# A change to a kernel

A Trainium2 kernel in raw Bass. Each change is traced through the code before it is run; then its result is given, and at the end why.

## The inputs

From the reference program:

~~~python
kernel_name = 'mk_decoder_preln_d4_seqx_r8_b63dd3'
~~~

The reference program's inputs, by name, type and shape:

~~~text
x: float32 [8, 128, 128]
ctx_1024: float32 [8, 128, 128]
mask_Bx1xSxS2_ik1: int32 [8, 1, 128, 128]
L0_attn_Wi: float32 [128, 128]
L0_attn_Wf: float32 [128, 128]
L0_attn_Wg: float32 [128, 128]
L0_attn_Wo: float32 [128, 128]
L0_attn_ni: float32 [128]
L0_attn_nf: float32 [128]
L0_attn_ng: float32 [128]
L0_attn_no: float32 [128]
L0_attn_nout: float32 [128]
L0_xattn_Wq: float32 [128, 128]
L0_xattn_Wk: float32 [128, 128]
L0_xattn_Wv: float32 [128, 128]
L0_xattn_Wo: float32 [128, 128]
L0_xattn_q_norm_w: float32 [8]
L0_xattn_k_norm_w: float32 [8]
L0_ffn_Wg: float32 [128, 8]
L0_ffn_bg: float32 [8]
L0_ffn_We: float32 [8, 128, 128]
L0_ffn_be: float32 [8, 128]
L1_attn_WQ: float32 [128, 128]
L1_attn_WK: float32 [128, 128]
L1_attn_WV: float32 [128, 128]
L1_attn_WO: float32 [128, 128]
L1_xattn_Wq: float32 [128, 128]
L1_xattn_bq: float32 [128]
L1_xattn_Wkv: float32 [128, 256]
L1_xattn_bkv: float32 [256]
L1_xattn_Wo: float32 [128, 128]
L1_xattn_bo: float32 [128]
L1_ffn_Wg: float32 [128, 6]
L1_ffn_bg: float32 [6]
L1_ffn_W1: float32 [6, 128, 256]
L1_ffn_b1: float32 [6, 256]
L1_ffn_W2: float32 [6, 256, 128]
L1_ffn_b2: float32 [6, 128]
L2_attn_Wq: float32 [128, 128]
L2_attn_Wk: float32 [128, 128]
L2_attn_Wv: float32 [128, 128]
L2_attn_Wo: float32 [128, 128]
L2_attn_omega: float32 [128, 64]
L2_attn_W1: float32 [128, 512]
L2_attn_b1: float32 [512]
L2_attn_W2: float32 [512, 128]
L2_attn_b2: float32 [128]
L2_attn_gamma: float32 [128]
L2_attn_beta: float32 [128]
L2_xattn_Wq: float32 [128, 128]
L2_xattn_bq: float32 [128]
L2_xattn_Wk: float32 [128, 128]
L2_xattn_bk: float32 [128]
L2_xattn_Wv: float32 [128, 128]
L2_xattn_bv: float32 [128]
L2_xattn_Wo: float32 [128, 128]
L2_xattn_bo: float32 [128]
L2_ffn_gate_w: float32 [16, 128]
L2_ffn_w_gate: float32 [16, 128, 64]
L2_ffn_w_up: float32 [16, 128, 64]
L2_ffn_w_down: float32 [16, 64, 128]
L2_ffn_sw_gate: float32 [128, 64]
L2_ffn_sw_up: float32 [128, 64]
L2_ffn_sw_down: float32 [64, 128]
L3_attn_W_KQV: float32 [384, 128]
L3_attn_W_O: float32 [128, 128]
L3_xattn_Wk: float32 [128, 128]
L3_xattn_Wv: float32 [128, 128]
L3_xattn_bv: float32 [128]
L3_xattn_Wq: float32 [128, 128]
L3_xattn_bq: float32 [128]
L3_xattn_Wo: float32 [128, 128]
L3_xattn_bo: float32 [128]
L3_ffn_routing_token: float32 [128]
L3_ffn_light_gamma: float32 [128]
L3_ffn_light_w1: float32 [128, 64]
L3_ffn_light_b1: float32 [64]
L3_ffn_light_w2: float32 [64, 128]
L3_ffn_light_b2: float32 [128]
L3_ffn_heavy_gamma: float32 [128]
L3_ffn_heavy_w1: float32 [128, 512]
L3_ffn_heavy_b1: float32 [512]
L3_ffn_heavy_w2: float32 [512, 128]
L3_ffn_heavy_b2: float32 [128]
~~~

## The kernel

This version passes the check below. Parts that the changes do not touch are left out, as marked.

~~~python
from contextlib import ExitStack
import numpy as np
import concourse.bass as bass
from concourse import mybir
F32 = mybir.dt.float32
BF16 = mybir.dt.bfloat16
I32 = mybir.dt.int32
ALU = mybir.AluOpType
ACT = mybir.ActivationFunctionType
AX = mybir.AxisListType
P = 128
B = 8
GB = 4
GROUPS = B // GB
W4 = GB * P
H = 16
HD = P // H
HG = 4
VW = 32
E0, E1, E2, K2 = 8, 6, 16, 8
HID1 = 256
HE2 = 64
MH, MD = 2, 64
MAGIC = 12582912.0
NEG = -1.0e30
LAYERS = ["pre", "L0a", "L0x", "L0f", "L1a", "L1x", "L1f", "L2a", "L2x", "L2f", "L3a", "L3x", "L3f"]
DESCENT = 50
ROUND = 6
PICKED = float(min(128 * 9 // 8, P))
STAGES = len(LAYERS) - 1
EVEN_FIRST = np.concatenate([np.arange(h * HD, (h + 1) * HD) for h in [*range(0, H, 2), *range(1, H, 2)]])
def weight_plan():
# ... lines 33 to 48 left out
ROWS = [("ni", P), ("nf", P), ("ng", P), ("nout", P), ("no", P), ("qn", HD), ("kn", HD), ("bg0", E0), ("bg1", E1),
        ("L1x_bv", P), ("L1x_bo", P), ("L2a_b2", P), ("L2x_bv", P), ("L2x_bo", P), ("L3x_bv", P), ("L3x_bo", P),
        ("L3f_lb2", P), ("L3f_hb2", P), ("L3f_rt", P)]
COLS = [("L1x_bq", 1), ("L1x_bk", 1), ("L2x_bq", 1), ("L2x_bk", 1), ("L3x_bq", 1), ("L1f_b1", 2 * E1),
        ("L2a_b1", 4), ("gamma", 1), ("beta", 1), ("L3f_lg", 1), ("L3f_lb1", 1), ("L3f_hg", 1), ("L3f_hb1", 4)]
CONSTS = [("ident", P), ("heads", HG), ("heads_x", HG), ("c0", HD), ("s0", HD), ("c3", HD), ("s3", HD), ("keepT", P), ("tri", E0 * E0), ("ident3", E2)]
BCONSTS = [("identb", P), ("causalb", P), ("alibi", H * P)]
def offsets(plan):
    at, out = 0, {}
    for name, n in plan:
        out[name] = (at, n)
        at += n
    return out, at
WPLAN = weight_plan()
WOFF, NW = offsets([x for v in WPLAN.values() for x in v])
ROFF, NR = offsets(ROWS)
COFF, NC = offsets(COLS)
KOFF, NK = offsets(CONSTS)
BOFF, NB = offsets(BCONSTS)
def weave(*programs):
    at = [next(p, None) for p in programs]
    while any(a is not None for a in at):
        i = min((a, i) for i, a in enumerate(at) if a is not None)[1]
        at[i] = next(programs[i], None)
def build(nc, x_d, ctx_d, mask_d, w_d, r_d, c_d, k_d, b_d, out_d, marks):
    stack = ExitStack()
    known = dict(marks)
    def sb(name, shape, dt=F32):
        return stack.enter_context(nc.sbuf_tensor(name, shape, dt))
# ... lines 78 to 102 left out
    class Tiles:
        def __init__(self, g):
            def own(name, shape, dt=F32):
                return sb(f"{name}{g}", shape, dt)
# ... lines 107 to 125 left out
            self.qT3 = qk[:, :].bitcast(BF16)[:, 0:3 * W4].rearrange("p (j n) -> p j n", j=3)
            self.ot = [v[:, :, :].rearrange("p b d -> p (b d)") for v in (self.td, self.tc, self.xn)] + [self.xnT[:, :]]
            self.KTm = own("KTm", [P, 2, HG, P])
            self.vaug = own("vaug", [P, GB, H, VW])
            self.vv = own("vv", [P, GB, MH, MD + 1])
            self.mx, self.rc = own("mx", [P, 2, H // 2]), own("rc", [P, H])
            self.rc3 = own("rc3", [P, GB - 1, H])
            self.co, self.coT = own("co", [P, GB, P]), own("coT", [P, W4])
            self.cin = self.co
            self.mask = self.coT[:, :].bitcast(I32).rearrange("p (b k) -> p b k", b=GB)
            self.dmask = own("dmask", [P, GB, P], BF16)
            self.lg, self.lgm = own("lg", [P, GB, E2]), own("lgm", [P, GB, E2])
            self.sel, self.gw = own("sel", [P, GB, E2]), own("gw", [P, GB, E2])
# ... lines 139 to 144 left out
    ps = stack.enter_context(nc.psum_tensor("ps", [P, 8 * 512], F32))
    def banks_of(g):
        def bank(i, n=1):
            return ps[:, (4 * g + i) * 512:(4 * g + i + n) * 512]
        return bank
    all_banks = ps[:, :].rearrange("p (b c) -> p b c", c=512)
    def pair(g, half):
        return all_banks[:, 4 * g + 2 * half:4 * g + 2 * half + 2, :]
    def heads_of(pr2):
        return pr2.rearrange("p i (j k) -> p i j k", j=HG)
    def w(name, rows=P):
        at, n = WOFF[name]
        return wt[0:rows, at:at + n]
    def row(name, rows=P):
        at, n = ROFF[name]
        return rowt[0:rows, at:at + n]
    def col(name, i=0, rows=P):
        return colt[0:rows, COFF[name][0] + i:COFF[name][0] + i + 1]
    def const(name):
        at, n = KOFF[name]
        return kt[:, at:at + n]
    def four(t):
        return t.rearrange("p (b d) -> p b d", b=GB)
    ident = const("ident")
    def bconst(name):
        at, n = BOFF[name]
        return bt[:, at:at + n]
    identb = bconst("identb")
    causalb = bconst("causalb")
    alibi = bconst("alibi").rearrange("p (h k) -> p h k", k=P)
    loaded = {n: stack.enter_context(nc.semaphore(f"loaded_{n}"))
              for n in list(WPLAN) + ["rows", "consts", "alibi", "x0", "x1", "ctx0", "ctx1", "mask0", "mask1"]}
    stored = stack.enter_context(nc.semaphore("stored"))
    descent = stack.enter_context(nc.semaphore("descent_step"))
    semaphores = {f"pre_{e}": stack.enter_context(nc.semaphore(f"pre_{e}")) for e in ("tensor", "vector", "gpsimd")}
    semaphores |= {f"{l}_{e}{g}": stack.enter_context(nc.semaphore(f"{l}_{e}{g}"))
                   for l in LAYERS[1:] for e in ("tensor", "vector", "scalar", "gpsimd") for g in range(GROUPS)}
    class Steps:
        def __init__(self, who, group=None):
            self.who, self.group, self.count = who, group, {}
        def begin(self, layer):
            self.layer = layer
            self.sem = f"{layer}_{self.who}" + ("" if self.group is None else str(self.group))
        def step(self, name=None):
            n = self.count[self.sem] = self.count.get(self.sem, 0) + 1
            if name is not None:
                marks[self.group, f"{self.layer}.{name}"] = (self.sem, n)
            return semaphores[self.sem], 1
        def at(self, name, group=None):
            g = None if name.startswith("pre.") else self.group if group is None else group
            sem, n = known.get((g, name), ("pre_vector", 1))
            return semaphores[sem], n
        def last(self, back=0):
            return semaphores[self.sem], self.count[self.sem] - back
    def beat(turn, k=0):
        return 30 + 10 * turn + k
    BEHIND = {"L0f": 5.5, "L1x": 4.5, "L1f": 10.5, "L2x": 4.5, "L2f": 5.5, "L3x": 4.5}
    def ahead(n, l, k):
        return n - 1, (35 + k / 10 if l == "L2x" else beat(2 * GB + 1, k))
    SCALES = {l: (float(P if l == "L2x" else HD) ** -0.5,) * 2 for l in ("L0x", "L1a", "L2x", "L3a")}
    SCALES["L1x"] = (float(HD) ** -0.5, 0.5)
    UNITS = 2 * GB
    HH = H // 2
    LEAD = 3
    LAST_BIAS = {"L1x": "L1x_bo", "L2a": "L2a_b2", "L2x": "L2x_bo", "L3x": "L3x_bo", "L3f": "L3f_lb2"}
    def keys_of(t, b):
        return t.KT[:, b * P:(b + 1) * P].unsqueeze(1).to_broadcast([P, HG, P])
    def own_head(l):
        return const("heads_x" if l == "L1x" else "heads").unsqueeze(2).to_broadcast([P, HG, P])
    block = stack.enter_context(nc.Block())
    @block.sync
    def _(sp):
        def load_weights(l):
            at = WOFF[WPLAN[l][0][0]][0]
            n = sum(c for _, c in WPLAN[l])
            sp.dma_start(wt[:, at:at + n], w_d[:, at:at + n]).then_inc(loaded[l], 16)
        sp.dma_start(tiles[0].x[:, :, :], x_d[0:GB, :, :].rearrange("b p d -> p b d")).then_inc(loaded["x0"], 16)
        sp.dma_start(tiles[1].x[:, :, :], x_d[GB:B, :, :].rearrange("b p d -> p b d")).then_inc(loaded["x1"], 16)
        sp.dma_start(rowt[:, :], r_d.to_broadcast([P, NR])).then_inc(loaded["rows"], 16)
        sp.dma_start(colt[:, :], c_d).then_inc(loaded["rows"], 16)
        load_weights("L0a")
        first = BOFF["alibi"][0]
# ... lines 227 to 242 left out
    def _(pool):
# ... lines 244 to 250 left out
        for t in tiles:
            pool.memset(t.vaug[:, :, :, :], 1.0).then_inc(*p.step("vaug"))
            pool.memset(t.vv[:, :, :, :], 1.0).then_inc(*p.step("vv"))
        pool.memset(rt_k[:, :], 1.0 / PICKED).then_inc(*p.step("rt_k"))
        pool.wait_ge(*p.last())
        def program(g):
            s, t = Steps("gpsimd", g), tiles[g]
            def rsqrt(out, src, name):
                pool.wait_ge(*s.at(f"{s.layer}.{name}"))
                pool.tensor_tensor(out, src, negh[:, :], ALU.pow).then_inc(*s.step(name + "_r"))
            def spread_keys(n, l):
                first = 0 if l in ("L1x", "L2x") else 1
                for b in range(first, GB):
                    if g == 0 and b == 0 and l in BEHIND:
                        yield ahead(n, l, 6)
                    else:
                        yield n, ((1 + b if first == 0 else 19) if b < 2 else beat(2 * (b - 2) + g))
                    if b == first:
                        pool.wait_ge(*s.at(f"{l}.KT"))
                        if l == "L0x":
                            for other in range(GROUPS):
                                pool.wait_ge(*s.at("L0x.qrot", other))
                        if first == 0:
                            pool.wait_ge(*s.at(f"{l}.xn"))
                    if b >= 2:
                        pool.wait_ge(*s.at(f"{l}.S{b - 2}"))
                    pool.tensor_tensor(t.KTm[:, b % 2, :, :], keys_of(t, b), own_head(l), ALU.mult).then_inc(*s.step(f"keys{b}"))
                    if b == 1:
                        yield from add_bias(n, 19, l)
            def add_bias(n, phase, l):
                if l in LAST_BIAS:
                    yield n, phase
                    pool.wait_ge(*s.at(f"{l}.xn"))
                    pool.tensor_tensor(t.x[:, :, :], t.x[:, :, :], row(LAST_BIAS[l]).unsqueeze(1).to_broadcast([P, GB, P]), ALU.add)\
                        .then_inc(*s.step("xb"))
# ... lines 286 to 317 left out
    def _(pe):
        def mm(out, lhsT, rhs, start=True, stop=True, **k):
            return pe.matmul(out, lhsT, rhs, start=start, stop=stop, **k)
# ... lines 321 to 323 left out
        def program(g):
            s, t, bank = Steps("tensor", g), tiles[g], banks_of(g)
            x, xn, xnT, ctxT, QT, KT, pr, PT, hid = t.x, t.xn, t.xnT, t.ctxT, t.QT, t.KT, t.pr, t.PT, t.hid
            def seq(bk, b):
                return bank(bk)[:, b * P:(b + 1) * P]
            def turn_rows(bk, src, name):
                for b in range(GB):
                    ins = pe.transpose(seq(bk, b), src[:, b, :], ident)
                ins.then_inc(*s.step(name))
            def project_rows(bk, srcT, weight, name):
                for b in range(GB):
                    ins = mm(seq(bk, b), srcT[:, b * P:(b + 1) * P], weight)
                ins.then_inc(*s.step(name))
            def filler(k, out):
                for _ in range(k):
                    mm(out, identb, identb.unsqueeze(1).to_broadcast([P, HG, P]))
            def filler_behind(name, k, out, group=None):
                pe.wait_ge(*s.at(name, group))
                filler(k, out)
            def project_cols(bk, srcT, weight, name):
                mm(bank(bk), weight, srcT[:, :]).then_inc(*s.step(name))
            def attend(n, l):
                def masked(b, r):
                    out = bank(r)
                    if l == "L1x":
                        mm(out, identb, alibi[:, HG * r:HG * r + HG, :], stop=False)
                    else:
                        mask = t.dmask[:, b, :] if l == "L2x" else causalb
                        mm(out, identb, mask.unsqueeze(1).to_broadcast([P, HG, P]), stop=False)
                def scores(b):
                    pe.wait_ge(*s.at(f"{l}.keys{b}"))
                    for i in range(GB):
                        r = 32 * i
                        ins = mm(bank(i), QT[r:r + 32, b * P:(b + 1) * P], t.KTm[r:r + 32, b % 2, :, :], start=False, tile_position=(r, 0))
                    ins.then_inc(*s.step(f"S{b}"))
                def turned(u):
                    pe.wait_ge(*s.at(f"{l}.sub{u}"))
                    for i in range(2):
                        for j in range(HG):
                            ins = pe.transpose(heads_of(pair(g, u % 2))[:, i, j, :], pr[:, (u % 2) * HH + HG * i + j, :], ident)
                        if i or u % 2:
                            ins.then_inc(*s.step(f"T{u}.{i}"))
                def weighted(u):
                    b, half = divmod(u, 2)
                    for j in range(HH):
                        if half and j == 0:
                            pe.wait_ge(*s.at(f"{l}.exp{u}.0"))
                        if j == half * HG:
                            pe.wait_ge(*s.at(f"{l}.exp{u}.1"))
                        at = 32 * (j % HG)
                        ins = mm(bank(2 * half)[at:at + 32, j // HG * P:(j // HG + 1) * P], t.vaug[:, b, HH * half + j, :], PT[:, half * HH + j, :],
                                 tile_position=(0, at))
                    ins.then_inc(*s.step(f"O{u}"))
                def back(b):
                    for i in range(GB):
                        ins = pe.transpose(seq((b + 1) % GB, i), t.ot[b][:, i * P:(i + 1) * P], ident)
                    ins.then_inc(*s.step(f"OR{b}"))
# ... lines 381 to 383 left out
                if l == "L2x":
                    pe.wait_ge(*s.at("L0a.dmask"))
                masked(0, 1)
                pe.wait_ge(*s.at(f"{l}.vaug"))
                masked(0, 2)
                if l in ("L1x", "L2x"):
                    yield n, (4.7 if g and l in BEHIND else 4)
                    pe.wait_ge(*s.at(f"{l}.xnT"))
                    project_cols(0, xnT, w(f"{l}_wq"), "q")
                masked(0, 3)
                yield n, (4.6 if g == 0 and l in BEHIND else 20)
                pe.wait_ge(*s.at(f"{l}.QT"))
                masked(0, 0)
                scores(0)
                for b in range(GB):
                    turn, more = 2 * b + g, b + 1 < GB
                    yield n, beat(turn - 1, 5)
                    turned(2 * b)
                    yield n, beat(turn, 0)
                    turned(2 * b + 1)
                    weighted(2 * b)
# ... lines 405 to 407 left out
                    if more:
                        masked(b + 1, 3)
                        pe.wait_ge(*s.at(f"{l}.OT{2 * b}"))
                        masked(b + 1, 0)
                        yield n, beat(turn, 6)
# ... lines 413 to 423 left out
            def out_proj(n, l, weight):
                yield n, (beat(2 * GB - 1, 8) if g == 0 else 130)
                if g == GROUPS - 1:
                    filler(8 if LAYERS[n + 2] in ("L0f", "L1f", "L2f") else 3, banks_of(0)(0))
                pe.wait_ge(*s.at(f"{l}.co{GB - 1}"))
                turn_rows(3 * g, t.co, "coTp")
                yield n, (beat(2 * GB + 1, 1) if g == 0 else 131)
                if g == GROUPS - 1:
                    filler(2, banks_of(0)(0))
                pe.wait_ge(*s.at(f"{l}.coT"))
                project_rows(3 - 3 * g, t.coT, weight, "y")
            def gates(bk, weight, n):
                for b in range(GB):
                    ins = mm(bank(bk)[:, b * n:(b + 1) * n], xnT[:, b * P:(b + 1) * P], weight)
                ins.then_inc(*s.step("lg"))
            def turn_keys():
                pe.wait_ge(*s.at("L0a.x"))
                pe.wait_ge(*s.at("L0x.krot"))
                turn_rows(1, t.td, "KTp")
            def turn_gates(n, l, k, phase):
                yield n, phase
                pe.wait_ge(*s.at(f"{l}.gw"))
                for b in range(GB):
                    ins = pe.transpose(bank(3)[0:k, b * P:(b + 1) * P], t.gw[:, b, 0:k], ident)
                ins.then_inc(*s.step("gwTp"))
            def gate_bias(n, l, k, bias, phase):
                yield n, phase
                pe.wait_ge(*s.at(f"{l}.gwT"))
                for b in range(GB):
                    ins = mm(seq(3, b), t.gwTT[0:k, b * P:(b + 1) * P], bias)
                ins.then_inc(*s.step("gb"))
# ... lines 455 to 589 left out
                    def hidden(e):
                        for c in range(2):
                            k = 2 * e + c
                            if k >= 2:
                                pe.wait_ge(*s.at(f"L1f.h{k - 2}"))
                            mm(bank(c), w("L1f_w1")[:, k * P:(k + 1) * P], xnT[:, :]).then_inc(*s.step(f"a{k}"))
# ... lines 596 to 614 left out
                    def features(m, b):
                        return bank(2 * m, 2)[:, MH * b * P:MH * (b + 1) * P]
# ... lines 617 to 672 left out
                    def gate_up(c):
                        if c:
                            pe.wait_ge(*s.at(f"L2f.mul{c - 1}"))
                        r = P if c < 8 else HE2
                        mm(bank(0)[0:r, :], w("L2f_wg")[:, c * P:(c + 1) * P] if c < 8 else w("L2f_sg"), xnT[:, :]).then_inc(*s.step(f"g{c}"))
                        mm(bank(1)[0:r, :], w("L2f_wu")[:, c * P:(c + 1) * P] if c < 8 else w("L2f_su"), xnT[:, :]).then_inc(*s.step(f"u{c}"))
# ... lines 679 to 778 left out
    def _(act):
# ... lines 780 to 783 left out
        def program(g):
            s, t, bank = Steps("scalar", g), tiles[g], banks_of(g)
            QT, KT, pr, PT, hid, tc = t.QT, t.KT, t.pr, t.PT, t.hid, t.tc
            def read(out, src, need, name):
                act.wait_ge(*s.at(f"{s.layer}.{need}"))
                act.activation(out, src, ACT.Copy).then_inc(*s.step(name))
            def rounded(k, name):
                act.wait_ge(*s.at(f"L0a.{name}_s"))
                for i in range(k - k // 3, k):
                    act.activation(t.ta[:, i, :], t.ta[:, i, :], ACT.Identity, scale=t.s12b[:, i:i + 1], bias=magic[:, 0:1]).then_inc(*s.step(name + "a"))
            def logarithm(m, need):
                part = slice(m * GB * H, (m + 1) * GB * H)
                act.wait_ge(*s.at(need))
                act.activation(t.y2[:, part], t.v2[:, part], ACT.Ln, bias=tiny[:, 0:1], scale=1.0 / HD).then_inc(*s.step("log"))
            def inverse_root(m, name):
                part = slice(m * GB * H, (m + 1) * GB * H)
                act.wait_ge(*s.last())
                act.activation(t.y2[:, part], t.y2[:, part], ACT.Exp, scale=-0.5).then_inc(*s.step(name))
            def values():
                act.wait_ge(*s.at(f"{s.layer}.v"))
                V = bank(2).rearrange("p (b h d) -> p b h d", b=GB, h=H)
                act.activation(t.vaug[:, :, :, 0:HD], V, ACT.Copy).then_inc(*s.step("vaug"))
            def attend(n, l):
                def exponentials(u):
                    half = u % 2
                    P2, T2 = PT[:, half * HH:(half + 1) * HH, :].rearrange("p (i j) k -> p i j k", i=2), heads_of(pair(g, half))
                    if u >= 2:
                        act.wait_ge(*s.at(f"{l}.O{u - 2}"))
                    if half == 0:
                        act.wait_ge(*s.at(f"{l}.T{u}.1"))
                        act.activation(P2, T2, ACT.Exp, scale=SCALES[l][half]).then_inc(*s.step(f"exp{u}.1"))
                    else:
                        for i in range(2):
                            act.wait_ge(*s.at(f"{l}.T{u}.{i}"))
                            act.activation(P2[:, i, :, :], T2[:, i, :, :], ACT.Exp, scale=SCALES[l][half]).then_inc(*s.step(f"exp{u}.{i}"))
                def weighted_out(u):
                    b, half = divmod(u, 2)
                    read(t.ot[b][:, 2 * half * P:2 * (half + 1) * P], bank(2 * half)[:, 0:2 * P], f"O{u}", f"OT{u}")
                for b in range(GB):
                    turn = 2 * b + g
                    yield n, beat(turn - 1, 5)
                    exponentials(2 * b)
                    yield n, beat(turn, 0)
                    exponentials(2 * b + 1)
                    weighted_out(2 * b)
                    weighted_out(2 * b + 1)
                yield n, (beat(2 * GB - 1, 8) if g == 0 else 130)
                read(t.coT[:, :], bank(3 * g), "coTp", "coT")
            for n, l in enumerate(LAYERS[1:STAGES + 1]):
# ... lines 833 to 889 left out
                if l in ("L0x", "L3a"):
                    yield n, 5
                    if l == "L0x":
                        act.wait_ge(*s.at("L0x.q"))
                        act.activation(t.ta[:, 0:GB, :], four(bank(0)), ACT.Square).then_inc(*s.step("qsq"))
                        yield n, 6
                        logarithm(0, "L0x.qv")
                        inverse_root(0, "qroot")
                    if l == "L3a":
                        values()
                    yield n, 9
                    if l == "L0x" and g == 0:
                        read(KT, bank(1), "KTp", "KT")
                    read(QT, bank(0), "QTp", "QT")
                    if l == "L3a" or g == GROUPS - 1:
                        read(KT, bank(1), "KTp", "KT")
                    yield from attend(n, l)
                if l in ("L1a", "L1x", "L2x"):
                    yield n, (4.05 if g == 0 and l in BEHIND else 5)
                    act.wait_ge(*s.at(f"{l}.q"))
                    if l == "L1a":
                        act.activation(QT, bank(0), ACT.Copy).then_inc(*s.step("QT"))
                    else:
                        act.activation(QT, bank(0), ACT.Identity, bias=col(f"{l}_bq")).then_inc(*s.step("QT"))
                    if l == "L1a":
                        read(KT, bank(1), "k", "KT")
                        values()
                    yield from attend(n, l)
                if l in ("L0f", "L1f"):
                    k = E0 if l == "L0f" else E1
                    yield n, (7.8 if l == "L1f" and g == 0 else 8)
                    act.wait_ge(*s.at(f"{l}.lgs"))
                    act.activation(t.lgm[:, :, 0:k], t.lgm[:, :, 0:k], ACT.Exp).then_inc(*s.step("lge"))
                    if l == "L1f":
                        for i in range(2):
# ... lines 925 to 1021 left out
    def _(dve):
        def wide(v, n=P):
            return v.unsqueeze(2).to_broadcast([P, v.shape[1], n])
        def over(v, n=GB):
            return v.unsqueeze(1).to_broadcast([P, n, v.shape[1]])
# ... lines 1027 to 1064 left out
        def program(g):
# ... lines 1066 to 1068 left out
            def variance(src, eps, name):
                for b in range(GB):
                    dve.bn_stats(t.st[:, b, :], src[:, b, :]).then_inc(*s.step())
                for b in range(GB):
                    dve.wait_ge(*s.last(GB - 1))
                    dve.bn_aggr(t.mv[:, b, :], t.st[:, b, :]).then_inc(*s.step())
                dve.wait_ge(*s.last())
                dve.tensor_scalar(t.ve[:, :], t.mv[:, :, 1], eps, None, ALU.add).then_inc(*s.step(name))
            def square_norm(mul, add, op):
                dve.wait_ge(*s.at(f"{s.layer}.var_r"))
                dve.tensor_tensor(s4[:, 0:GB], t.rs[:, :], t.rs[:, :], ALU.mult).then_inc(*s.step())
                dve.wait_ge(*s.last())
                dve.tensor_tensor(s4[:, 0:GB], s4[:, 0:GB], t.mv[:, :, 1], ALU.mult).then_inc(*s.step())
                dve.wait_ge(*s.last())
                dve.tensor_scalar(s4[:, 0:GB], s4[:, 0:GB], mul, add, ALU.mult, op).then_inc(*s.step("ms"))
            def squares(src):
                for b in range(GB):
                    dve.scalar_tensor_tensor(tb[:, b, :], src[:, b, :], 1.0, src[:, b, :], ALU.mult, ALU.mult,
                                             accum_out=s4[:, b:b + 1]).then_inc(*s.step())
                dve.wait_ge(*s.last())
            def mean_square(src, eps, name):
                squares(src)
                dve.tensor_scalar(s4[:, 0:GB], s4[:, 0:GB], 1.0 / P, eps, ALU.mult, ALU.add).then_inc(*s.step(name))
            def by_rms(dst, src, weight=None):
                for b in range(GB):
                    if weight is None:
                        dve.tensor_scalar(dst[:, b, :], src[:, b, :], s4b[:, b:b + 1], None, ALU.mult).then_inc(*s.step())
                    else:
                        dve.scalar_tensor_tensor(dst[:, b, :], src[:, b, :], s4b[:, b:b + 1], row(weight), ALU.mult, ALU.mult).then_inc(*s.step())
                dve.wait_ge(*s.last())
            def rounded(k, name):
                for i in range(k - k // 3):
                    dve.tensor_scalar(ta[:, i, :], ta[:, i, :], s12b[:, i:i + 1], MAGIC, ALU.mult, ALU.add).then_inc(*s.step(name))
            def scale_of(k, factor, name):
                dve.wait_ge(*s.last())
                dve.tensor_scalar(s12[:, 0:k], s12[:, 0:k], 1e-5, None, ALU.max).then_inc(*s.step())
                dve.wait_ge(*s.last())
                dve.reciprocal(s12b[:, 0:k], s12[:, 0:k]).then_inc(*s.step())
                dve.wait_ge(*s.last())
                every = s12b[:, 0:k].rearrange("p (j b) -> p j b", b=GB)
                dve.scalar_tensor_tensor(every, every, 127.0, over(factor, k // GB), ALU.mult, ALU.mult).then_inc(*s.step(name + "_s"))
                dve.wait_ge(*s.last())
                rounded(k, name)
            def mean_of_heads(m, name):
                part = t.v2[:, m * GB * H:(m + 1) * GB * H]
                dve.tensor_reduce(part, ta[:, m * GB:m * GB + GB, :].rearrange("p b (h d) -> p (b h) d", h=H), AX.X, ALU.add).then_inc(*s.step(name))
            def rotate(v, cos, sin, out, name, swap):
                h = GB * H
                tmp = ta[:, 8:12, :].rearrange("p b (h d) -> p (b h) d", h=H)
                o = out[:, :, :].rearrange("p b (h d) -> p (b h) d", h=H)
                dve.tensor_tensor(o, v, cos.unsqueeze(1).to_broadcast([P, h, HD]), ALU.mult).then_inc(*s.step())
                one, two = (slice(0, HD // 2), slice(HD // 2, HD)) if swap == "half" else (slice(0, HD, 2), slice(1, HD, 2))
                for a, b in ((one, two), (two, one)):
                    dve.tensor_tensor(tmp[:, :, a], v[:, :, b], sin[:, a].unsqueeze(1).to_broadcast([P, h, HD // 2]), ALU.mult).then_inc(*s.step())
                dve.wait_ge(*s.last())
                dve.tensor_tensor(out[:, :, :], out[:, :, :], ta[:, 8:12, :], ALU.add).then_inc(*s.step(name))
                dve.wait_ge(*s.last())
            def first_keys(l):
                dve.wait_ge(*s.at(f"{l}.KT"))
                dve.tensor_tensor(t.KTm[:, 0, :, :], keys_of(t, 0), own_head(l), ALU.mult).then_inc(*s.step("keys0"))
            def attend(n, l):
                def normal():
                    dve.wait_ge(*s.at(f"{l}.OR1"))
                    O = all_banks[:, 4 * g + 1:4 * g + GB, :].rearrange("p b (h d) -> p b h d", h=H)
                    dve.reciprocal(t.rc3[:, :, :], O[:, :, :, HD]).then_inc(*s.step())
                    dve.wait_ge(*s.last())
                    dve.tensor_tensor(t.co[:, 0:GB - 1, :].rearrange("p b (h d) -> p b h d", h=H), O[:, :, :, 0:HD],
                                      t.rc3[:, :, :].unsqueeze(3).to_broadcast([P, GB - 1, H, HD]), ALU.mult).then_inc(*s.step(f"co{GB - 2}"))
                def normal_last():
                    dve.wait_ge(*s.at(f"{l}.OR{GB - 1}"))
                    O = bank(0).rearrange("p (h d) -> p h d", h=H)
                    dve.reciprocal(t.rc[:, :], O[:, :, HD]).then_inc(*s.step())
                    dve.wait_ge(*s.last())
                    dve.tensor_tensor(t.co[:, GB - 1, :].rearrange("p (h d) -> p h d", h=H), O[:, :, 0:HD],
                                      wide(t.rc[:, :], HD), ALU.mult).then_inc(*s.step(f"co{GB - 1}"))
                if l in ("L1a", "L3a"):
                    yield n, 19
                    first_keys(l)
                if l in ("L1x", "L2x"):
                    yield (ahead(n, l, 6) if g == 0 and l in BEHIND else (n, 3))
                    dve.wait_ge(*s.at(f"{l}.v"))
                    dve.tensor_tensor(t.vaug[:, :, :, 0:HD], bank(2).rearrange("p (b h d) -> p b h d", b=GB, h=H),
                                      row(f"{l}_bv").rearrange("p (h d) -> p h d", h=H).unsqueeze(1).to_broadcast([P, GB, H, HD]), ALU.add)\
                       .then_inc(*s.step("vaug"))
                for u in range(UNITS):
                    b, half = divmod(u, 2)
                    yield n, beat(2 * b + g, 1 + half)
                    S, top = heads_of(pair(g, half)), t.mx[:, half, :].rearrange("p (i j) -> p i j", i=2)
                    dve.wait_ge(*s.at(f"{l}.S{b}"))
                    dve.tensor_reduce(top, S, AX.X, ALU.max).then_inc(*s.step())
                    if u >= 2:
                        dve.wait_ge(*s.at(f"{l}.T{u - 2}.1"))
                    dve.wait_ge(*s.last())
                    dve.tensor_tensor(pr[:, half * HH:(half + 1) * HH, :].rearrange("p (i j) k -> p i j k", i=2), S,
                                      top.unsqueeze(3).to_broadcast([P, 2, HG, P]), ALU.subtract).then_inc(*s.step(f"sub{u}"))
                yield n, beat(2 * GB + (-1, 1)[g], 3)
                normal()
                yield n, beat(2 * GB + (-1, 1)[g], 4)
                normal_last()
            def add(n, l, bk, need="y", name="x", phase=200):
                yield n, phase
                dve.wait_ge(*s.at(f"{l}.{need}"))
                if l in LAST_BIAS:
                    dve.wait_ge(*s.at(f"{l}.xb"))
                dve.tensor_tensor(x[:, :, :], four(bank(bk)), x[:, :, :], ALU.add).then_inc(*s.step(name))
                dve.wait_ge(*s.last())
            def top2(n, l, k, bias):
                yield n, 6
                dve.wait_ge(*s.at(f"{l}.lg"))
                L = lg[:, :, 0:k]
# ... lines 1179 to 1230 left out
            for n, l in enumerate(LAYERS[1:STAGES + 1]):
# ... lines 1232 to 1241 left out
                if l == "L0a":
# ... lines 1243 to 1271 left out
                    I = four(bank(0))
# ... lines 1273 to 1289 left out
                    dve.tensor_scalar(t.dmask[:, :, :], t.mask, 0.0, -1e20, ALU.is_equal, ALU.mult).then_inc(*s.step("dmask"))
# ... lines 1291 to 1296 left out
                    def variance_of(total, eps, name):
                        dve.wait_ge(*s.last())
                        dve.tensor_tensor(var, f, f, ALU.mult).then_inc(*s.step())
                        dve.wait_ge(*s.last())
                        dve.scalar_tensor_tensor(var, var, 1.0 / P, total, ALU.mult, ALU.mult).then_inc(*s.step())
                        dve.wait_ge(*s.last())
                        dve.tensor_scalar(var, var, eps, None, ALU.add).then_inc(*s.step(name))
# ... lines 1304 to 1335 left out
                    def rotate_keys():
                        raw = ta[:, GB:2 * GB, :].rearrange("p b (h d) -> p (b h) d", h=H)
                        dve.wait_ge(*s.at("L0x.kroot"))
                        dve.tensor_tensor(raw, td[:, :, :].rearrange("p b (h d) -> p (b h) d", h=H),
                                          wide(t.y2[:, GB * H:2 * GB * H], HD), ALU.mult).then_inc(*s.step())
                        dve.wait_ge(*s.last())
                        rotate(raw, cw[1][:, :], sw[1][:, :], td, "krot", "half")
# ... lines 1343 to 1352 left out
                    dve.tensor_tensor(new, new, wide(t.y2[:, 0:GB * H], HD), ALU.mult).then_inc(*s.step("qrot"))
# ... lines 1354 to 1373 left out
                if l == "L2a":
                    def feature(m):
                        dve.wait_ge(*s.at(f"L2a.ze{m}"))
                        dve.tensor_scalar(pr[:, 8 * m:8 * m + 8, :], pr[:, 8 * m:8 * m + 8, :], float(P) ** -0.5, 1e-6, ALU.mult, ALU.add).then_inc(*s.step(f"phi{m}"))
                    for m in range(2):
                        yield n, 7 + 2 * g + m + (1 if g == 1 and m == 1 else 0)
                        dve.wait_ge(*s.at(f"L2a.z{m}"))
                        Z = bank(2 * m, 2).rearrange("p (h k) -> p h k", k=P)
# ... lines 1382 to 1394 left out
                    O = bank(0, MH).rearrange("p (h c) -> p h c", h=MH)[:, :, 0:GB * (MD + 1)].rearrange("p h (b d) -> p h b d", b=GB)
# ... lines 1396 to 1420 left out
                    def times_up(c):
                        r = P if c < 8 else HE2
                        dve.wait_ge(*s.at(f"L2f.silu{c}"))
                        dve.wait_ge(*s.at(f"L2f.u{c}"))
                        if c >= 4:
                            dve.wait_ge(*s.at(f"L2f.down{c - 4}"))
                        dve.tensor_tensor(hid[0:r, c % 4, :], bank(1)[0:r, :], hid[0:r, 4 + c % 2, :], ALU.mult)\
                           .then_inc(*s.step(f"mul{c}"))
# ... lines 1429 to 1467 left out
                if l == "L3x":
# ... lines 1469 to 1473 left out
                    S = four(bank(3))
                    dve.tensor_reduce(s4[:, 0:GB], S, AX.X, ALU.max).then_inc(*s.step())
                    dve.wait_ge(*s.last())
                    dve.tensor_tensor(pr[:, 0:GB, :], S, wide(s4[:, 0:GB]), ALU.subtract).then_inc(*s.step("sub"))
# ... lines 1478 to 1531 left out
def constants():
    f = np.float32
    k = np.zeros((P, NK), f)
    def put(name, v):
        k[:, KOFF[name][0]:KOFF[name][0] + KOFF[name][1]] = v
    put("ident", np.eye(P, dtype=f))
    r = np.arange(P)
    heads = (r[:, None] // HD % HG == np.arange(HG)[None, :]).astype(f)
# ... lines 1540 to 1556 left out
    put("tri", np.tile((e[None, :] < e[:, None]).astype(f).reshape(1, -1), (P, 1)))
    bf = mybir.dt.np(BF16)
    kb = np.zeros((P, NB), bf)
    def putb(name, v):
        kb[:, BOFF[name][0]:BOFF[name][0] + BOFF[name][1]] = v
    putb("identb", np.eye(P))
    putb("causalb", np.where(r[None, :] > r[:, None], f(NEG), f(0.0)))
    rel = np.abs(r[None, :] - r[:, None]).astype(f)
    i = np.arange(H // 2)
    slopes = np.concatenate([f(2.0) ** (1 - i), f(2.0) ** -i]).astype(f)
    putb("alibi", (-slopes[None, :, None] * rel[:, None, :]).reshape(P, -1))
    return k, kb
def pack(a):
    f = np.float32
    w = np.zeros((P, NW), f)
    def put(name, v):
        at, n = WOFF[name]
        w[0:v.shape[0], at:at + n] = v
# ... lines 1575 to 1611 left out
    rows = [a["L0_attn_ni"], a["L0_attn_nf"], a["L0_attn_ng"], a["L0_attn_nout"], a["L0_attn_no"],
            a["L0_xattn_q_norm_w"], a["L0_xattn_k_norm_w"], a["L0_ffn_bg"], a["L1_ffn_bg"],
            a["L1_xattn_bkv"][P:][EVEN_FIRST], a["L1_xattn_bo"], a["L2_attn_b2"], a["L2_xattn_bv"], a["L2_xattn_bo"],
            a["L3_xattn_bv"], a["L3_xattn_bo"], a["L3_ffn_light_b2"], a["L3_ffn_heavy_b2"],
            a["L3_ffn_routing_token"].reshape(P)]
# ... lines 1617 to 1623 left out
        at, n = COFF[name]
# ... lines 1625 to 1627 left out
def kernel(**inputs):
# ... lines 1629 to 1636 left out
    for _ in range(2):
        nc = _bacc.Bacc("TRN2", target_bir_lowering=False, num_devices=1)
        args = [nc.dram_tensor("in_" + n, v.shape, mybir.dt.from_np(v.dtype), kind="ExternalInput").ap() for n, v in arrays.items()]
        out = nc.dram_tensor("out_0", (B, P, P), F32, kind="ExternalOutput").ap()
# ... lines 1641 to 1644 left out
~~~

## The check

Each version is built for the chip and then run in the instruction-level simulator with its race detector on. The run must end, and the outputs must be finite and agree with the reference within bounds. A version can fail by a data race, a semaphore race, a deadlock, NaN or inf, wrong values, a read of memory that it has not written, or a refusal by the build. The simulator fills memory that was never written with NaN and refuses most reads of bytes that still belong to an earlier tile.

## Change 1, to the kernel above

~~~diff
--- before.py
+++ after.py
@@ -23,6 +23,9 @@
 MH, MD = 2, 64
 MAGIC = 12582912.0
 NEG = -1.0e30
+CAUSAL = ("L0x", "L1a", "L3a")
+HK = P // 2
+PK = 6 * HK
 LAYERS = ["pre", "L0a", "L0x", "L0f", "L1a", "L1x", "L1f", "L2a", "L2x", "L2f", "L3a", "L3x", "L3f"]
 DESCENT = 50
 ROUND = 6
@@ -52,7 +55,7 @@
 COLS = [("L1x_bq", 1), ("L1x_bk", 1), ("L2x_bq", 1), ("L2x_bk", 1), ("L3x_bq", 1), ("L1f_b1", 2 * E1),
         ("L2a_b1", 4), ("gamma", 1), ("beta", 1), ("L3f_lg", 1), ("L3f_lb1", 1), ("L3f_hg", 1), ("L3f_hb1", 4)]
 CONSTS = [("ident", P), ("heads", HG), ("heads_x", HG), ("c0", HD), ("s0", HD), ("c3", HD), ("s3", HD), ("keepT", P), ("tri", E0 * E0), ("ident3", E2)]
-BCONSTS = [("identb", P), ("causalb", P), ("alibi", H * P)]
+BCONSTS = [("identb", P), ("corner", P // 2), ("alibi", H * P)]
 def offsets(plan):
     at, out = 0, {}
     for name, n in plan:
@@ -129,6 +132,7 @@
             self.vaug = own("vaug", [P, GB, H, VW])
             self.vv = own("vv", [P, GB, MH, MD + 1])
             self.mx, self.rc = own("mx", [P, 2, H // 2]), own("rc", [P, H])
+            self.KTw = own("KTw", [P, GB, P + P // 2])
             self.rc3 = own("rc3", [P, GB - 1, H])
             self.co, self.coT = own("co", [P, GB, P]), own("coT", [P, W4])
             self.cin = self.co
@@ -150,6 +154,10 @@
     all_banks = ps[:, :].rearrange("p (b c) -> p b c", c=512)
     def pair(g, half):
         return all_banks[:, 4 * g + 2 * half:4 * g + 2 * half + 2, :]
+    def packed(v2):
+        return v2[:, :, 0:PK].rearrange("p i (q k) -> p i q k", k=HK)
+    def strips(v):
+        return v.rearrange("p (i j) k -> p i (j k)", j=HG)
     def heads_of(pr2):
         return pr2.rearrange("p i (j k) -> p i j k", j=HG)
     def w(name, rows=P):
@@ -170,7 +178,7 @@
         at, n = BOFF[name]
         return bt[:, at:at + n]
     identb = bconst("identb")
-    causalb = bconst("causalb")
+    corner = bconst("corner")
     alibi = bconst("alibi").rearrange("p (h k) -> p h k", k=P)
     loaded = {n: stack.enter_context(nc.semaphore(f"loaded_{n}"))
               for n in list(WPLAN) + ["rows", "consts", "alibi", "x0", "x1", "ctx0", "ctx1", "mask0", "mask1"]}
@@ -207,9 +215,17 @@
     HH = H // 2
     LEAD = 3
     LAST_BIAS = {"L1x": "L1x_bo", "L2a": "L2a_b2", "L2x": "L2x_bo", "L3x": "L3x_bo", "L3f": "L3f_lb2"}
-    def keys_of(t, b):
+    def keys_of(t, b, l):
+        if l in CAUSAL:
+            early_late_early = t.KTw[:, b, :]
+            return bass.AP(tensor=early_late_early.tensor, offset=early_late_early.offset, ap=[early_late_early.ap[0], [0, 2], [HK, 2], [1, P]])
         return t.KT[:, b * P:(b + 1) * P].unsqueeze(1).to_broadcast([P, HG, P])
+    def keys_by_head(t, b, l):
+        out = t.KTm[:, b % 2, :, :]
+        return out.rearrange("p (a c) k -> p a c k", a=2) if l in CAUSAL else out
     def own_head(l):
+        if l in CAUSAL:
+            return const("heads").rearrange("p (a c) -> p a c", a=2).unsqueeze(3).to_broadcast([P, 2, 2, P])
         return const("heads_x" if l == "L1x" else "heads").unsqueeze(2).to_broadcast([P, HG, P])
     block = stack.enter_context(nc.Block())
     @block.sync
@@ -265,6 +281,10 @@
                         yield ahead(n, l, 6)
                     else:
                         yield n, ((1 + b if first == 0 else 19) if b < 2 else beat(2 * (b - 2) + g))
+                    if b == first and l in ("L0x", "L3a"):
+                        pool.wait_ge(*s.at(f"{l}.qrot"))
+                        pool.wait_ge(*s.at(f"{l}.krot"))
+                        pool.memset(t.PT[:, :, 0:HK], 0.0).then_inc(*s.step("blank"))
                     if b == first:
                         pool.wait_ge(*s.at(f"{l}.KT"))
                         if l == "L0x":
@@ -274,7 +294,7 @@
                             pool.wait_ge(*s.at(f"{l}.xn"))
                     if b >= 2:
                         pool.wait_ge(*s.at(f"{l}.S{b - 2}"))
-                    pool.tensor_tensor(t.KTm[:, b % 2, :, :], keys_of(t, b), own_head(l), ALU.mult).then_inc(*s.step(f"keys{b}"))
+                    pool.tensor_tensor(keys_by_head(t, b, l), keys_of(t, b, l), own_head(l), ALU.mult).then_inc(*s.step(f"keys{b}"))
                     if b == 1:
                         yield from add_bias(n, 19, l)
             def add_bias(n, phase, l):
@@ -347,15 +367,53 @@
                     out = bank(r)
                     if l == "L1x":
                         mm(out, identb, alibi[:, HG * r:HG * r + HG, :], stop=False)
+                    elif l == "L2x":
+                        mm(out, identb, t.dmask[:, b, :].unsqueeze(1).to_broadcast([P, HG, P]), stop=False)
                     else:
-                        mask = t.dmask[:, b, :] if l == "L2x" else causalb
-                        mm(out, identb, mask.unsqueeze(1).to_broadcast([P, HG, P]), stop=False)
+                        mm(out[:, HK:5 * HK], identb, corner.unsqueeze(1).to_broadcast([P, 4, HK]), stop=False, skip_group_check=True)
                 def scores(b):
                     pe.wait_ge(*s.at(f"{l}.keys{b}"))
                     for i in range(GB):
                         r = 32 * i
                         ins = mm(bank(i), QT[r:r + 32, b * P:(b + 1) * P], t.KTm[r:r + 32, b % 2, :, :], start=False, tile_position=(r, 0))
                     ins.then_inc(*s.step(f"S{b}"))
+                def packed_scores(b):
+                    pe.wait_ge(*s.at(f"{l}.keys{b}"))
+                    for late in (1, 0):
+                        for pairs_of in range(2):
+                            for i in range(GB):
+                                r = 32 * i
+                                out = bank(i)[HK * pairs_of:HK * pairs_of + HK, :]
+                                K = t.KTm[r:r + 32, b % 2, 2 * pairs_of:2 * pairs_of + 2, :].rearrange("p c k -> p (c k)")
+                                Q = QT[r:r + 32, b * P + HK * late:b * P + HK * late + HK]
+                                if late:
+                                    out = out.rearrange("p (c k) -> p c k", c=2)[:, :, 0:P]
+                                else:
+                                    out, K = out[:, 2 * HK:4 * HK], K.rearrange("p (q k) -> p q k", k=HK)[:, 0:4:3, :]
+                                ins = mm(out, Q, K, start=False, tile_position=(r, HK * pairs_of), skip_group_check=True)
+                    ins.then_inc(*s.step(f"S{b}"))
+                def packed_turned(u):
+                    pe.wait_ge(*s.at(f"{l}.sub{u}"))
+                    if u >= 2 and u % 2 == 0:
+                        pe.wait_ge(*s.at(f"{l}.OT{u // 2 - 1}"))
+                    half = u % 2
+                    for i in range(2):
+                        out = bank(2 * half + i)
+                        for k in (0, 2, 1):
+                            ins = pe.transpose(out[:, (0, 2, 1)[k] * P:((0, 2, 1)[k] + 1) * P], pr[:, 4 * (2 * half + i) + k, :], ident)
+                        if i or half:
+                            ins.then_inc(*s.step(f"T{u}.{i}"))
+                def packed_weighted(u, start):
+                    b, half = divmod(u, 2)
+                    pe.wait_ge(*s.at(f"{l}.exp{u}"))
+                    for i in range(2):
+                        out = bank(2 * half)[:, i * P:(i + 1) * P] if b == GB - 1 else bank(2 * half + i)[:, PK:PK + P]
+                        for j in range(HG):
+                            at = 32 * j
+                            slot = HH * half + HG * i + 2 * (j % 2) + j // 2
+                            ins = mm(out[at:at + 32, :], t.vaug[:, b, HH * half + HG * i + j, :], PT[:, slot, :], start=start,
+                                     tile_position=(0, at), skip_group_check=True)
+                    ins.then_inc(*s.step(f"O{u}"))
                 def turned(u):
                     pe.wait_ge(*s.at(f"{l}.sub{u}"))
                     for i in range(2):
@@ -394,8 +452,28 @@
                 yield n, (4.6 if g == 0 and l in BEHIND else 20)
                 pe.wait_ge(*s.at(f"{l}.QT"))
                 masked(0, 0)
-                scores(0)
-                for b in range(GB):
+                if l in CAUSAL:
+                    packed_scores(0)
+                else:
+                    scores(0)
+                for b in range(GB if l in CAUSAL else 0):
+                    turn, more = 2 * b + g, b + 1 < GB
+                    yield n, beat(turn - 1, 5)
+                    packed_turned(2 * b)
+                    yield n, beat(turn, 0)
+                    packed_turned(2 * b + 1)
+                    if more:
+                        pe.wait_ge(*s.at(f"{l}.exp{2 * b}"))
+                        masked(b + 1, 0)
+                        masked(b + 1, 1)
+                    packed_weighted(2 * b, not more)
+                    packed_weighted(2 * b + 1, True)
+                    if more:
+                        masked(b + 1, 2)
+                        masked(b + 1, 3)
+                        yield n, beat(turn, 6)
+                        packed_scores(b + 1)
+                for b in range(0 if l in CAUSAL else GB):
                     turn, more = 2 * b + g, b + 1 < GB
                     yield n, beat(turn - 1, 5)
                     turned(2 * b)
@@ -802,7 +880,13 @@
             def values():
                 act.wait_ge(*s.at(f"{s.layer}.v"))
                 V = bank(2).rearrange("p (b h d) -> p b h d", b=GB, h=H)
-                act.activation(t.vaug[:, :, :, 0:HD], V, ACT.Copy).then_inc(*s.step("vaug"))
+                act.activation(t.vaug[:, :, 0:H:2, 0:HD], V[:, :, 0:H:2, :], ACT.Copy).then_inc(*s.step())
+                early, late = slice(0, HK), slice(HK, P)
+                act.activation(t.vaug[early, :, 1:H:2, 0:HD], V[late, :, 1:H:2, :], ACT.Copy).then_inc(*s.step())
+                act.activation(t.vaug[late, :, 1:H:2, 0:HD], V[early, :, 1:H:2, :], ACT.Copy).then_inc(*s.step("vaug"))
+            def keys(need):
+                read(t.KTw[:, :, 0:P], four(bank(1)), need, "KTn")
+                read(t.KTw[:, :, P:P + HK], four(bank(1))[:, :, 0:HK], need, "KT")
             def attend(n, l):
                 def exponentials(u):
                     half = u % 2
@@ -819,7 +903,40 @@
                 def weighted_out(u):
                     b, half = divmod(u, 2)
                     read(t.ot[b][:, 2 * half * P:2 * (half + 1) * P], bank(2 * half)[:, 0:2 * P], f"O{u}", f"OT{u}")
-                for b in range(GB):
+                def packed_exponentials(u):
+                    half = u % 2
+                    P2 = PT[:, half * HH:(half + 1) * HH, :].rearrange("p (i j) k -> p i j k", i=2)
+                    T2 = packed(pair(g, half))
+                    scale = SCALES[l][half]
+                    if u >= 2:
+                        act.wait_ge(*s.at(f"{l}.O{u - 2}"))
+                    if half == 0:
+                        act.wait_ge(*s.at(f"{l}.T{u}.1"))
+                        act.activation(P2[:, :, :, HK:P], T2[:, :, 0:4, :], ACT.Exp, scale=scale).then_inc(*s.step())
+                    else:
+                        for i in range(2):
+                            act.wait_ge(*s.at(f"{l}.T{u}.{i}"))
+                            act.activation(P2[:, i, :, HK:P], T2[:, i, 0:4, :], ACT.Exp, scale=scale).then_inc(*s.step())
+                    if u < 2 and l in ("L0x", "L3a"):
+                        act.wait_ge(*s.at(f"{l}.blank"))
+                    for c in range(2):
+                        rows = slice(c * HK, (c + 1) * HK)
+                        act.activation(P2[rows, :, 2 * c:2 * c + 2, 0:HK], T2[rows, :, 4:6, :], ACT.Exp, scale=scale).then_inc(*s.step(f"exp{u}"))
+                def sums_out(b):
+                    read(t.ot[b].rearrange("p (i q) -> p i q", i=GB), all_banks[:, GB * g:GB * (g + 1), PK:PK + P], f"S{b + 1}", f"OT{b}")
+                for b in range(GB if l in CAUSAL else 0):
+                    turn = 2 * b + g
+                    yield n, beat(turn - 1, 5)
+                    packed_exponentials(2 * b)
+                    yield n, beat(turn, 0)
+                    packed_exponentials(2 * b + 1)
+                    if b + 1 < GB:
+                        yield n, beat(turn, 6)
+                        sums_out(b)
+                    else:
+                        weighted_out(2 * b)
+                        weighted_out(2 * b + 1)
+                for b in range(0 if l in CAUSAL else GB):
                     turn = 2 * b + g
                     yield n, beat(turn - 1, 5)
                     exponentials(2 * b)
@@ -899,10 +1016,10 @@
                         values()
                     yield n, 9
                     if l == "L0x" and g == 0:
-                        read(KT, bank(1), "KTp", "KT")
+                        keys("KTp")
                     read(QT, bank(0), "QTp", "QT")
                     if l == "L3a" or g == GROUPS - 1:
-                        read(KT, bank(1), "KTp", "KT")
+                        keys("KTp")
                     yield from attend(n, l)
                 if l in ("L1a", "L1x", "L2x"):
                     yield n, (4.05 if g == 0 and l in BEHIND else 5)
@@ -912,7 +1029,7 @@
                     else:
                         act.activation(QT, bank(0), ACT.Identity, bias=col(f"{l}_bq")).then_inc(*s.step("QT"))
                     if l == "L1a":
-                        read(KT, bank(1), "k", "KT")
+                        keys("k")
                         values()
                     yield from attend(n, l)
                 if l in ("L0f", "L1f"):
@@ -1125,7 +1242,7 @@
                 dve.wait_ge(*s.last())
             def first_keys(l):
                 dve.wait_ge(*s.at(f"{l}.KT"))
-                dve.tensor_tensor(t.KTm[:, 0, :, :], keys_of(t, 0), own_head(l), ALU.mult).then_inc(*s.step("keys0"))
+                dve.tensor_tensor(keys_by_head(t, 0, l), keys_of(t, 0, l), own_head(l), ALU.mult).then_inc(*s.step("keys0"))
             def attend(n, l):
                 def normal():
                     dve.wait_ge(*s.at(f"{l}.OR1"))
@@ -1150,7 +1267,26 @@
                     dve.tensor_tensor(t.vaug[:, :, :, 0:HD], bank(2).rearrange("p (b h d) -> p b h d", b=GB, h=H),
                                       row(f"{l}_bv").rearrange("p (h d) -> p h d", h=H).unsqueeze(1).to_broadcast([P, GB, H, HD]), ALU.add)\
                        .then_inc(*s.step("vaug"))
-                for u in range(UNITS):
+                for u in range(UNITS if l in CAUSAL else 0):
+                    b, half = divmod(u, 2)
+                    yield n, beat(2 * b + g, 1 + half)
+                    blocks, strips = all_banks[:, GB * g:GB * (g + 1), 0:PK], slice(2 * half, 2 * half + 2)
+                    late = bass.AP(tensor=blocks.tensor, offset=blocks.offset, ap=[blocks.ap[0], blocks.ap[1], [4 * HK, 2], [1, P]])
+                    early = blocks[:, :, 2 * HK:4 * HK].rearrange("p i (c k) -> p i c k", c=2)
+                    of_late, of_early = (t.mx[:, k, :].rearrange("p (i c) -> p i c", i=GB) for k in range(2))
+                    if half == 0:
+                        dve.wait_ge(*s.at(f"{l}.S{b}"))
+                        dve.tensor_reduce(of_late, late, AX.X, ALU.max).then_inc(*s.step())
+                        dve.tensor_reduce(of_early, early, AX.X, ALU.max).then_inc(*s.step())
+                        dve.wait_ge(*s.last())
+                    if u >= 2:
+                        dve.wait_ge(*s.at(f"{l}.T{u - 2}.1"))
+                    out = pr.rearrange("p (i j) k -> p i j k", i=GB)[:, strips, :, :]
+                    dve.tensor_tensor(out[:, :, 1, :].rearrange("p i (c k) -> p i c k", c=2), early[:, strips, :, :],
+                                      of_early[:, strips, :].unsqueeze(3).to_broadcast([P, 2, 2, HK]), ALU.subtract).then_inc(*s.step())
+                    dve.tensor_tensor(out[:, :, 0:3:2, :], late[:, strips, :, :],
+                                      of_late[:, strips, :].unsqueeze(3).to_broadcast([P, 2, 2, P]), ALU.subtract).then_inc(*s.step(f"sub{u}"))
+                for u in range(0 if l in CAUSAL else UNITS):
                     b, half = divmod(u, 2)
                     yield n, beat(2 * b + g, 1 + half)
                     S, top = heads_of(pair(g, half)), t.mx[:, half, :].rearrange("p (i j) -> p i j", i=2)
@@ -1560,7 +1696,7 @@
     def putb(name, v):
         kb[:, BOFF[name][0]:BOFF[name][0] + BOFF[name][1]] = v
     putb("identb", np.eye(P))
-    putb("causalb", np.where(r[None, :] > r[:, None], f(NEG), f(0.0)))
+    putb("corner", np.where(r[None, 0:P // 2] > r[:, None] % (P // 2), f(NEG), f(0.0)))
     rel = np.abs(r[None, :] - r[:, None]).astype(f)
     i = np.arange(H // 2)
     slopes = np.concatenate([f(2.0) ** (1 - i), f(2.0) ** -i]).astype(f)
~~~

### Trace

1. The diff, in order.
- Constants: `CAUSAL`, `HK`=64, `PK`=384; `causalb` (128 wide) becomes `corner` (64).
- New buffer `KTw` [P,4,192]; helpers `packed`, `strips`.
- `keys_of`, `keys_by_head`, `own_head` gain a causal layout of `KTm`.
- Pool: a `blank` memset of `PT[:, :, 0:HK]` in L0x and L3a.
- PE: `masked` covers columns 64 to 319; `packed_scores`, `packed_turned`, `packed_weighted` and their loop.
- ACT: `values` swaps partition halves for odd heads; `keys`; `packed_exponentials`; `sums_out`.
- DVE: packed maxima and subtractions.

2. Is the key order right? `keys` writes KTw columns 0..127 (early, late), then 128..191 (early again); the second read bears the mark `KT`. The hand-built AP has steps `[0, 2], [HK, 2], [1, P]`: c=0 starts at 0 (early, late), c=1 at 64 (late, early), ending at column 191 of 192. Dim 0 keeps the row step, as the Trainium skill's SBUF page requires. The mask `heads` splits into (a c), head 2a+c. In bounds and consistent. Pool's and DVE's key builders both wait `KT`.

3. Scores, bank i, rows 32i. Pair a writes partitions 64a..64a+63. Late queries go to columns 0..127 (c=0) and 256..383 (c=1). Early queries go to 128..255 with `0:4:3`, blocks 0 and 3 of (early, late, late, early), both early. So the six 64-wide blocks are: late/early, late/late, early/early, early/early, late/late, late/early. `corner` covers `HK:5 * HK`, blocks 1 to 4, exactly the triangular ones, with `r % 64`. Shapes: 256 streamed elements against [64,2,128], and 128 against 128.

4. Do blocks 0 and 5, never masked, accumulate on stale data? `masked` starts with start=True, which on the Trainium skill's PSUM page clears the bits of the whole 2 KiB bank on the written quadrants. Scores with start=False then add on 64..319 and overwrite 0..63 and 320..383. Each bank takes scores from one row tile only. This closes.

5. Maxima: `late` takes columns 0..127 and 256..383, `early` 128..255; `mx` holds 4×2 values of each. One wait on `last()` covers both reduces, and half 1 comes later on the same queue. Next-b reduces overwrite `mx` only after S{b+1}, which PE issues after waiting sub{2b+1}. `pr` slots 0 and 2 get late, slot 1 early; sub{u} waits `T{u - 2}.1`, and that mark exists for both parities.

6. Transposes: slot 0 to columns 0..127, slot 2 to 128..255, slot 1 to 256..383. Reading q=0..3 gives (a0,c0), (a1,c0), (a0,c1), (a1,c1), slot 2c+a. `2 * (j % 2) + j // 2` for head j=2a+c is the same. Early blocks 4 and 5 hold c=0 on partitions 0..63 and c=1 on 64..127; ACT copies `rows` to slots 2c, 2c+1, columns 0..63. For c=1 the partition order is late, early, which matches `vaug[early, ..1:H:2] = V[late]` and its mirror. Values agree. Start partitions are 0 and 64, and the APs have three free dims.

7. Who zeroes the opposite half of the early columns? `blank`, awaited by `if u < 2 and l in ("L0x", "L3a")`. The earlier exps write only HK:P, disjoint bytes. L1a depends on zeros left from L0x, and packed exps never write the zero quadrants. Whether L0f or L1a use aliases of `PT` is in left-out lines of `__init__`; nothing printed shows such a write. L1x overwrites PT fully, and L3a blanks again.

8. Bank reuse, first trip b=0. turned(0) writes banks 0,1 after sub0 while sub1 reads 2,3; exp0 reads 0,1 while turned(1) writes 2,3. PE then waits exp0, whose mark is the second of the two c-steps, before masked(1,0) and masked(1,1). weighted(0) uses start=False in columns 384..511: bits just cleared, so it overwrites. weighted(1) waits exp1 and starts with True in banks 2,3; masked(1,2) and masked(1,3) then clear bits but not data. S1 follows on the same queue, where matmuls complete in order, so `sums_out(0)` on S1 sees all sums.

9. Middle, b=1, 2: `packed_turned` waits `OT{u // 2 - 1}` at even u, so the sums are out before banks are rewritten. Last, b=3: start=True, banks 0 and 2, columns 0..255, after exp6 and exp7; the second start clears bits only, and nothing accumulates. `weighted_out` waits O6 and O7. No wait cycle: S{b+1} needs keys and exps, and OT{b} needs S{b+1}.

10. Missing marks: OT3, OT4 and OT5 no longer exist in causal layers, and `at` silently falls back to `("pre_vector", 1)`. Could the left-out tail that calls `back` lose a wait? PE has already waited OT0, OT1 and OT2 before turned(2), (4) and (6), so `ot[0..2]` are complete whatever those lines name; OT6 and OT7 still exist. The layout of `ot` (strip i at i·128, head j at 32j) is the old one.

11. After S{b+1}, ACT's `sums_out` reads columns 384..511 of all four banks while DVE's reduces read 0..383 of the same banks, with nothing ordering them. The bytes are disjoint and both are reads. The PSUM page says ScalarE and VectorE reads of one bank and quadrant collide on silicon, reads against reads included. A race needs at least one write in the ordinary sense; whether the simulator's conflict check counts two reads is not shown. This stays open as the main risk.

12. Writes against reads in those banks: PE's next write is turned(2b+2), behind both sub{2b+2} and OT{b}. DVE's sub{2b+3} reads banks 2,3, and PE waits for it before turned(2b+3). These are ordered.

13. `values` gives three ACT steps, the last marked `vaug`; PE waits it before masked(0,2). ACT is strict FIFO, so all reads of bank 2 precede. L1x and L2x rewrite vaug unswapped through DVE. KTw grows each partition by 6 KiB over both groups; the total cannot be formed.

14. Weighing: layout, mask, bits and waits agree through the last trip. The riskiest access is `sums_out` beside the reduces; against writes it is closed by the `OT{u // 2 - 1}` wait. Left are the read/read bank overlap and the reliance of L1a on L0x's zeros. The forecast is a pass, with a bank conflict the likeliest failure.

Verdict before the run: it passes the check (chance of passing: 70 in 100).

### Result

The version failed with a data race.

~~~text
PsumBankConflict: PSUM bank conflict (core 0): Activation READ(ps) and the earlier DVE READ(ps) both use PSUM bank 0, partitions 0-31, and nothing orders them: the earlier instruction is DVE instruction #236 and engine Activation is only synchronized with DVE instructions through #232.
Prior Instruction I-5428 : DVE TensorReduce out=[dt.float32@mx0_set+8:[[16, 128], [1, 8]]] in=[dt.float32@ps_set+128:[[4096, 128], [512, 4], [64, 2], [1, 64]]] op=AluOpType.max axis=AxisListType.X  update:S[L0x_vector0]++1
Current Instruction I-4150 : ACT Activation wait:S[L0x_tensor0]>=12 out=[dt.float32@td0_set:[[512, 128], [1, 512]]] in=[dt.float32@ps_set+384:[[4096, 128], [512, 4], [1, 128]], 0, 1, 0] func=ActivationFunctionType.Copy  update:S[L0x_scalar0]++1
~~~

## Trying a fix

Step 11 found this fault. `sums_out(0)`, the ACT read at `ps_set+384` waiting `L0x_tensor0` >= 12, meets DVE's early reduce #236 at `ps_set+128` in bank 0, while ACT knows DVE only through #232. DVE must wait `OT{b - 1}` before its reduces; its later subtractions then follow too.

~~~diff
--- before.py
+++ after.py
@@ -1277,4 +1277,6 @@
                     if half == 0:
                         dve.wait_ge(*s.at(f"{l}.S{b}"))
+                        if b:
+                            dve.wait_ge(*s.at(f"{l}.OT{b - 1}"))
                         dve.tensor_reduce(of_late, late, AX.X, ALU.max).then_inc(*s.step())
                         dve.tensor_reduce(of_early, early, AX.X, ALU.max).then_inc(*s.step())
~~~

Each `sums_out` now ends before any DVE read of that trip, and it already follows the earlier trip's DVE reads through S{b+1}. No wait cycle appears: `OT{b - 1}` needs S{b} and the other group's previous turn, whose subtractions stand earlier in DVE's queue. No step is added, so counts hold. The remaining risks are hidden ones: L1a's reliance on zeros in `PT` and waits in left-out lines. A pass is more likely than not. Chance of passing: 77 in 100.

The patched version passed the check.

The pass confirms, in the simulator, that the patch cures the fault; the patched version was not run on a chip. The new wait covers trips 1 to 3 in both groups and gives up the overlap of `sums_out` with the same group's maxima and subtractions on DVE, whose reads of the same banks the rule forbids beside it. DVE's queue is in order, so whatever stands behind the wait is held as well. "DVE must wait `OT{b - 1}`" is too strong: making `sums_out(b)` wait for `sub{2 * b + 3}` would also order the reads. No other printed place needs mending.

## Why change 1 failed

The Trainium skill's PSUM page decides the case: two engines on one bank and quadrant collide, reads against reads and disjoint columns included. Before the change, PE waited `OT{2 * b}` before `masked(b + 1, 0)`, and likely `OT{2 * b + 1}` in left-out lines, so the next scores followed ACT's reads. A chip is harmed when the reads coincide: error 1004, and mostly wrong data in the colliding reads.

The trace in hindsight. Step 11 had the exact pair and cited the page's rule. It then weakened the rule with "A race needs at least one write in the ordinary sense" and left the point open. The check's list names "a data race" and exempts no pair of reads, so the step should have ended as the expected fault.

Step 14 still lists "the read/read bank overlap" as left, yet forecasts a pass. The `OT{u // 2 - 1}` wait that it leans on orders PE's later transposes after the ACT read, not DVE's reduces against it. Step 12's orders against PE writes hold, but likewise leave DVE against ACT untouched.

The worry in step 7, L1a's use of zeros left by L0x, was left alone by the patch, and the patched version passed with that reliance in place.

To carry over. When a change moves a PSUM read onto a mark that also releases another engine's read, check bank and quadrant, not columns or write status: unordered reads by two engines of one bank and quadrant are already a conflict.
